# Ordering of the Pool engine's constant-mask construction, and the semaphores that track the zero fill of the expert row buffer

A Trainium2 kernel in raw Bass, reviewed for correctness before it was run.

## The reference

~~~python
import numpy as np
import jax
import jax.numpy as jnp
def _softmax(x, axis=-1):
    return jax.nn.softmax(x, axis=axis)
def _gelu(x):
    return jax.nn.gelu(x, approximate=True)
def _silu(x):
    return jax.nn.silu(x)
def _sigmoid(x):
    return jax.nn.sigmoid(x)
def _layernorm(x, axis=-1, eps=1e-05):
    m = jnp.mean(x, axis=axis, keepdims=True)
    v = jnp.var(x, axis=axis, keepdims=True)
    return (x - m) / jnp.sqrt(v + eps)
def _scatter_add(tgt, idx, src, axis=0):
    return tgt.at[idx].add(src)
def _segment_sum(src, seg, n):
    return jax.ops.segment_sum(src, seg, n)
kernel_name = 'mk_seq_preln_d1_jaxref_r8_daf3a8'
def setup_inputs(seed: int=0):
    np.random.seed(seed)
    _w = jnp.asarray
    def _L0_attn_setup():
        import jax, jax.numpy as jnp
        import numpy as np
        D_MODEL = 256
        N_HEADS = 16
        HEAD_DIM = D_MODEL // N_HEADS
        WINDOW = 32
        G = 16
        LN_EPS = 1e-05
        def _sparse_mask(T, dtype=jnp.float32):
            i = jnp.arange(T)[:, None]
            j = jnp.arange(T)[None, :]
            band = (j <= i) & (j >= i - WINDOW + 1)
            neg = jnp.array(-jnp.inf, dtype)
            mask = jnp.full((G + T, G + T), neg, dtype)
            mask = mask.at[:G, :].set(0.0)
            mask = mask.at[:, :G].set(0.0)
            mask = mask.at[G:, G:].set(jnp.where(band, jnp.array(0.0, dtype), neg))
            return mask
        key = jax.random.key(seed)
        ks = jax.random.split(key, 6)
        B, T, D = (2, 256, D_MODEL)
        s = 1.0 / np.sqrt(D)
        return {'x': jax.random.normal(ks[0], (B, T, D), jnp.float32), 'global_tokens': jax.random.normal(ks[1], (1, G, D), jnp.float32) * 0.02, 'ln_scale': jnp.ones((D,), jnp.float32), 'ln_bias': jnp.zeros((D,), jnp.float32), 'Wq': jax.random.normal(ks[2], (D, D), jnp.float32) * s, 'Wk': jax.random.normal(ks[3], (D, D), jnp.float32) * s, 'Wv': jax.random.normal(ks[4], (D, D), jnp.float32) * s, 'Wo': jax.random.normal(ks[5], (D, D), jnp.float32) * s}
    _L0_attn_in = _L0_attn_setup()
    def _L0_ffn_setup():
        import jax, jax.numpy as jnp
        import numpy as np
        TOP_K = 6
        CAP_FACTOR = 2
        def _shared_swiglu(x, wg, wu, wd):
            return jax.nn.silu(x @ wg.T) * (x @ wu.T) @ wd.T
        key = jax.random.key(seed)
        ks = jax.random.split(key, 8)
        B, S, D, E, F, FS = (4, 256, 256, 64, 176, 352)
        scale = jnp.float32(0.02)
        return {'hidden_states': jax.random.normal(ks[0], (B, S, D), jnp.float32), 'gate_w': jax.random.normal(ks[1], (E, D), jnp.float32) * scale, 'w_gate': jax.random.normal(ks[2], (E, F, D), jnp.float32) * scale, 'w_up': jax.random.normal(ks[3], (E, F, D), jnp.float32) * scale, 'w_down': jax.random.normal(ks[4], (E, D, F), jnp.float32) * scale, 'sh_gate': jax.random.normal(ks[5], (FS, D), jnp.float32) * scale, 'sh_up': jax.random.normal(ks[6], (FS, D), jnp.float32) * scale, 'sh_down': jax.random.normal(ks[7], (D, FS), jnp.float32) * scale}
    _L0_ffn_in = _L0_ffn_setup()
    _d = {'L0_attn_x': _L0_attn_in['x'], 'L0_attn_global_tokens': _L0_attn_in['global_tokens'], 'L0_attn_ln_scale': _L0_attn_in['ln_scale'], 'L0_attn_ln_bias': _L0_attn_in['ln_bias'], 'L0_attn_Wq': _L0_attn_in['Wq'], 'L0_attn_Wk': _L0_attn_in['Wk'], 'L0_attn_Wv': _L0_attn_in['Wv'], 'L0_attn_Wo': _L0_attn_in['Wo'], 'L0_ffn_gate_w': _L0_ffn_in['gate_w'], 'L0_ffn_w_gate': _L0_ffn_in['w_gate'], 'L0_ffn_w_up': _L0_ffn_in['w_up'], 'L0_ffn_w_down': _L0_ffn_in['w_down'], 'L0_ffn_sh_gate': _L0_ffn_in['sh_gate'], 'L0_ffn_sh_up': _L0_ffn_in['sh_up'], 'L0_ffn_sh_down': _L0_ffn_in['sh_down']}
    _x0 = _d['L0_attn_x']
    _d['L0_attn_x'] = jax.random.normal(jax.random.fold_in(jax.random.key(seed), 1), (1, 2048, 256), dtype=_x0.dtype)
    del _x0
    return _d
def reference(L0_attn_x, L0_attn_global_tokens, L0_attn_ln_scale, L0_attn_ln_bias, L0_attn_Wq, L0_attn_Wk, L0_attn_Wv, L0_attn_Wo, L0_ffn_gate_w, L0_ffn_w_gate, L0_ffn_w_up, L0_ffn_w_down, L0_ffn_sh_gate, L0_ffn_sh_up, L0_ffn_sh_down):
    def _L0_attn_ref(x, global_tokens, ln_scale, ln_bias, Wq, Wk, Wv, Wo):
        import jax, jax.numpy as jnp
        import numpy as np
        D_MODEL = 256
        N_HEADS = 16
        HEAD_DIM = D_MODEL // N_HEADS
        WINDOW = 32
        G = 16
        LN_EPS = 1e-05
        def _sparse_mask(T, dtype=jnp.float32):
            i = jnp.arange(T)[:, None]
            j = jnp.arange(T)[None, :]
            band = (j <= i) & (j >= i - WINDOW + 1)
            neg = jnp.array(-jnp.inf, dtype)
            mask = jnp.full((G + T, G + T), neg, dtype)
            mask = mask.at[:G, :].set(0.0)
            mask = mask.at[:, :G].set(0.0)
            mask = mask.at[G:, G:].set(jnp.where(band, jnp.array(0.0, dtype), neg))
            return mask
        B, T, D = x.shape
        residual = x
        mu = jnp.mean(x, axis=-1, keepdims=True)
        var = jnp.mean(jnp.square(x - mu), axis=-1, keepdims=True)
        xn = (x - mu) * jax.lax.rsqrt(var + LN_EPS) * ln_scale + ln_bias
        g = jnp.broadcast_to(global_tokens, (B, G, D))
        xg = jnp.concatenate([g, xn], axis=1)
        def proj(W):
            return (xg @ W.T).reshape(B, G + T, N_HEADS, HEAD_DIM)
        Q, K, V = (proj(Wq), proj(Wk), proj(Wv))
        scale = HEAD_DIM ** (-0.5)
        scores = jnp.einsum('bqhd,bkhd->bhqk', Q, K) * scale
        scores = scores + _sparse_mask(T, scores.dtype)[None, None]
        attn = jax.nn.softmax(scores, axis=-1)
        out = jnp.einsum('bhqk,bkhd->bqhd', attn, V).reshape(B, G + T, D)
        out = out[:, G:] @ Wo.T
        return out + residual
    def _L0_ffn_ref(hidden_states, gate_w, w_gate, w_up, w_down, sh_gate, sh_up, sh_down):
        import jax, jax.numpy as jnp
        import numpy as np
        TOP_K = 6
        CAP_FACTOR = 2
        def _shared_swiglu(x, wg, wu, wd):
            return jax.nn.silu(x @ wg.T) * (x @ wu.T) @ wd.T
        B, S, D = hidden_states.shape
        E = gate_w.shape[0]
        x = hidden_states.reshape(-1, D)
        N = x.shape[0]
        A = N * TOP_K
        C = CAP_FACTOR * ((A + E - 1) // E)
        scores = jax.nn.softmax(x @ gate_w.T, axis=-1)
        topk_w, topk_idx = jax.lax.top_k(scores, TOP_K)
        topk_w = topk_w / (topk_w.sum(-1, keepdims=True) + 1e-20)
        flat_e = topk_idx.reshape(-1)
        flat_w = topk_w.reshape(-1)
        order = jnp.argsort(flat_e)
        se = flat_e[order]
        st = order // TOP_K
        sw = flat_w[order]
        counts = jnp.bincount(flat_e, length=E)
        offsets = jnp.cumsum(counts) - counts
        pos = jnp.arange(A) - offsets[se]
        valid = pos < C
        pos_c = jnp.minimum(pos, C - 1)
        buf = jnp.zeros((E, C, D), x.dtype).at[se, pos_c].add(jnp.where(valid[:, None], x[st], jnp.zeros((), x.dtype)))
        g = jnp.einsum('ecd,efd->ecf', buf, w_gate)
        u = jnp.einsum('ecd,efd->ecf', buf, w_up)
        eo = jnp.einsum('ecf,edf->ecd', jax.nn.silu(g) * u, w_down)
        gathered = eo[se, pos_c] * (sw * valid.astype(sw.dtype))[:, None]
        y = jnp.zeros_like(x).at[st].add(gathered).reshape(B, S, D)
        return y + _shared_swiglu(hidden_states, sh_gate, sh_up, sh_down)
    x = L0_attn_x
    x = x + _L0_attn_ref(_layernorm(x, axis=-1), L0_attn_global_tokens, L0_attn_ln_scale, L0_attn_ln_bias, L0_attn_Wq, L0_attn_Wk, L0_attn_Wv, L0_attn_Wo)
    x = x + _L0_ffn_ref(_layernorm(x, axis=-1), L0_ffn_gate_w, L0_ffn_w_gate, L0_ffn_w_up, L0_ffn_w_down, L0_ffn_sh_gate, L0_ffn_sh_up, L0_ffn_sh_down)
    return x
_drawn_inputs = setup_inputs
def setup_inputs(seed=0):
    import zlib
    import numpy as np
    out = dict(_drawn_inputs(seed))
    spreads = {'L0_attn_ln_scale': (1.0, 0.2), 'L0_attn_ln_bias': (0.0, 0.1)}
    factors = {'L0_attn_global_tokens': 26.376,
     'L0_ffn_gate_w': 8.0,
     'L0_ffn_w_gate': 8.0,
     'L0_ffn_w_up': 8.0,
     'L0_ffn_w_down': 8.0,
     'L0_ffn_sh_gate': 5.791,
     'L0_ffn_sh_up': 5.729,
     'L0_ffn_sh_down': 5.73}
    for name, (base, spread) in spreads.items():
        noise = np.random.default_rng([zlib.crc32(name.encode()), seed]).standard_normal(out[name].shape)
        drawn = base * np.exp(spread * noise) if base else spread * noise
        out[name] = jnp.asarray(drawn.astype(out[name].dtype))
    for name, factor in factors.items():
        out[name] = (out[name] * factor).astype(out[name].dtype)
    return out
~~~

## The kernel before

This version failed with a data race:

~~~text
RaceCondition: Serialization hazard (Pool instruction with Q7 core 4 reading SBUF partitions 64-79 then Pool instruction with Q7 core 0 reading SBUF partitions 64-79): the earlier instruction is Pool instruction #25 and engine Pool is only synchronized with Pool instructions through #24 when the current instruction issues; two Q7 cores both reading, or both writing, the same 16 SBUF partitions at the same time can corrupt data and hang the Pool engine (seen on trn2 hardware). Make the Pool engine wait for the earlier instruction's completion before it issues the current one.
Earlier instruction:
I-6602 :  PL TensorScalarAffineSelect wait:S[cst]>=9 out=[dt.bfloat16@tri_set:[[128, 128], [1, 128]]] in=[R[Pool_zero], dt.bfloat16@tri_set:[[128, 128], [1, 128]]] base=0 pattern=[[1, 128]] channel_multiplier=-1 compare_op=AluOpType.is_gt fill_value=nan 
Current instruction:
I-6606 :  PL TensorScalarAffineSelect out=[dt.float32@mask_set+14336:[[224, 64], [112, 2], [1, 96]]] in=[R[Pool_val_-246811958_6607], dt.float32@mask_set+14336:[[224, 64], [112, 2], [1, 96]]] base=0 pattern=[[0, 2], [1, 96]] channel_multiplier=-1 compare_op=AluOpType.is_gt fill_value=nan  update:S[cst]++1
~~~

Parts that the change does not touch are left out, as marked.

~~~python
from contextlib import ExitStack
import concourse.bass as bass
from concourse import mybir
F32 = mybir.dt.float32
BF16 = mybir.dt.bfloat16
I32 = mybir.dt.int32
U32 = mybir.dt.uint32
ALU = mybir.AluOpType
ACT = mybir.ActivationFunctionType
AX = mybir.AxisListType
P = 128
T, D = 2048, 256
NT = T // P
DC = D // P
H, HD, G, WIN = 16, 16, 16, 32
BLK = 64
NB = P // BLK
WK = WIN + BLK
NK = WK + G
RG = 4
NJ = H // RG
HV = HD + 1
EX, TOPK, F, FS = 64, 6, 176, 352
CAP = 2 * ((T * TOPK + EX - 1) // EX)
MAIN = 256
TPE = CAP // P
FT = F - P
W1C = 2 * P + 64 + FT
META = D
ROW = 272
ZW = 2176
ZN = EX * P * ROW // (P * ZW)
LN_EPS = 1e-5
SM_SCALE = float(HD) ** -0.5
NEG = -1e30
BIG = 1 << 15
UN = 4
SG = 512
FC = 3
NQ = NT // 4
FSP = FC * P
# ... lines 42 to 62 left out
def build(nc, x, glob, ln_s, ln_b, wq, wk, wv, wo, gate, w1, w2, shg, shu, shd, out):
    rows = nc.dram_tensor("expert_rows", (EX * CAP, ROW), F32, kind="Internal").ap()
    acc_a = nc.dram_tensor("acc_a", (T + CAP, D), F32, kind="Internal").ap()
    acc_b = nc.dram_tensor("acc_b", (T + CAP, D), F32, kind="Internal").ap()
    with ExitStack() as ctx:
        def sb(name, shape, dt=F32):
            return ctx.enter_context(nc.sbuf_tensor(name, shape, dt))
        def sem(name):
            return ctx.enter_context(nc.semaphore(name))
        def sem2(name, n=2):
            return [sem(f"{name}{j}") for j in range(n)]
        PS = ctx.enter_context(nc.psum_tensor("PS", [P, 8, 512], F32))
# ... lines 75 to 79 left out
        ident = sb("ident", [P, P])
        tri = sb("tri", [P, P], BF16)
        ones = sb("ones", [P, P], BF16)
        mask = sb("mask", [P, NB, NK])
        parity = sb("parity", [P, 2])
        iota_e = sb("iota_e", [P, EX])
        token1 = sb("token1", [P, NT])
        spare1 = sb("spare1", [P, TPE])
        lns = sb("lns", [P, 2, DC])
        gT = sb("gT", [P, DC, G])
# ... lines 90 to 94 left out
        XN = sb("XN", [P, 2, D])
# ... lines 96 to 105 left out
        stats3 = sb("stats3", [P, 6])
        mv3 = sb("mv3", [P, 2])
        rstd3 = sb("rstd3", [P, 1])
        veps = sb("veps", [P, 1])
        power = sb("power", [P, NT])
        xnT = sb("xnT", [P, 2, DC, P])
        QT = sb("QT", [P, 2, DC, NB, 2, BLK])
        KW = sb("KW", [P, 2, DC, NB, NK])
        VS = sb("VS", [P, 2, H, HV])
        VW = sb("VW", [P, UN, NB, H, HV])
        SM = sb("SM", [P, 2, H, NK])
        smax = sb("smax", [P, 2, H])
        PT = sb("PT", [P, RG, NJ, P])
        rden = sb("rden", [P, H])
        AO = sb("AO", [P, 2, D])
        AOT = sb("AOT", [P, 2, DC, P])
        X1 = sb("X1", [P, NT, D])
        XR = sb("XR", [P, UN, ROW])
        X2T = sb("X2T", [P, 2, DC, P])
        gmax = sb("gmax", [P, 1])
        gexp = sb("gexp", [P, EX])
        gsum = sb("gsum", [P, 1])
        etop = sb("etop", [P, TOPK])
        esum = sb("esum", [P, 1])
        wsum = sb("wsum", [P, 1])
        winv = sb("winv", [P, 1])
        top = sb("top", [P, 8])
        topi = sb("topi", [P, 8], U32)
        hot = sb("hot", [P, 2, TOPK, EX], BF16)
        half = sb("half", [P, TOPK // 2, EX], BF16)
        hotp = sb("hotp", [P, TOPK, EX])
        M = sb("M", [P, 2, EX], BF16)
        Macc = sb("Macc", [P, EX], BF16)
        place = sb("place", [P, TOPK])
        over = sb("over", [P, TOPK])
        slotf = sb("slotf", [P, TOPK])
        slot = sb("slot", [P, UN, TOPK], I32)
        cmaxf = sb("cmaxf", [P, 1])
        cmax = sb("cmax", [P, 1], I32)
        TH = sb("TH", [P, FC, P])
        SG1 = sb("SG1", [P, FC, P])
        SH = sb("SH", [P, FC, P])
        W1 = sb("W1", [P, UN, DC, W1C])
        W2 = sb("W2", [P, UN, 2, D])
        XG = sb("XG", [P, UN, 2, ROW])
        XET = sb("XET", [P, 2, DC, MAIN])
        hit = sb("hit", [P, 2, TOPK])
        wsel = sb("wsel", [P, UN, 2])
        lost = sb("lost", [P, 2])
        dest = sb("dest", [P, UN, 2], I32)
        SL = sb("SL", [P, 2, 2, MAIN])
        HE = sb("HE", [P, 2, 2, MAIN])
        YE = sb("YE", [P, UN, 2, D])
        zero = sb("zero", [P, ZW])
        gkv_loaded, wq_loaded = sem("gkv_loaded"), sem("wq_loaded")
        ln_loaded, wog_loaded = sem("ln_loaded"), sem("wog_loaded")
        w2_clear = sem("w2_clear")
        ident_ready, mask_ready = sem("ident_ready"), sem("mask_ready")
        sh_loaded = sem("sh_loaded")
        init_done = sem("init_done")
        dconst = sem("dconst")
        zero_ready, tile_zeroed, tiles_zeroed = sem("zero_ready"), sem("tile_zeroed"), sem("tiles_zeroed")
        glob_done, glob_evac = sem("glob_done"), sem("glob_evac")
        x_loaded = sem2("x_loaded", 4)
        dve_l = sem("dve_l")
        norm_ready = sem("norm_ready")
        stat1, var1_ready, xn_ready = sem("stat1"), sem("var1_ready"), sem("xn_ready")
        tr_done, xt_evac, aot_evac = sem("tr_done"), sem("xt_evac"), sem("aot_evac")
        qk_done, qk_evac = sem("qk_done"), sem("qk_evac")
        vo_done, v_evac, x1_ready = sem("vo_done"), sem("v_evac"), sem("x1_ready")
        vw_loaded = sem2("vw_loaded", UN)
        s_done, s_read = sem("s_done"), sem("s_read")
        max_ready, exp_ready = sem("max_ready"), sem("exp_ready")
        pt_done, pt_evac, pv_done = sem("pt_done"), sem("pt_evac"), sem("pv_done")
        ao_ready, x2_ready = sem("ao_ready"), sem("x2_ready")
        var_ready, rstd_ready = sem("var_ready"), sem("rstd_ready")
        x2t_done, x2t_evac = sem("x2t_done"), sem("x2t_evac")
        gp_done = sem("gp_done")
        gmax_ready, gexp_ready, topi_ready = sem("gmax_ready"), sem("gexp_ready"), sem("topi_ready")
        choice_ready, wts_ready = sem("choice_ready"), sem("wts_ready")
        m_ready, macc_ready = sem("m_ready"), sem("macc_ready")
        pos_read = sem("pos_read")
        token_ready = sem("token_ready")
        slot_ready, slot_stored = sem("slot_ready"), sem2("slot_stored", UN)
        cnt_done, cmax_ready = sem("cnt_done"), sem("cmax_ready")
        routed = sem("routed")
        g_done, u_done = sem("g_done"), sem("u_done")
        tanh_ready, sg_ready = sem("tanh_ready"), sem("sg_ready")
        sh_mul, shd_done, sh_add = sem("sh_mul"), sem("shd_done"), sem("sh_add")
        a_ready, b_ready = sem("a_ready"), sem("b_ready")
        ew_loaded = sem2("ew_loaded", UN)
        idx_ready = sem("idx_ready")
        xg_loaded = sem2("xg_loaded", UN)
        dve_e = sem("dve_e")
        et_done, et_evac = sem("et_done"), sem("et_evac")
        gu_done, gt_done = sem("gu_done"), sem("gt_done")
        silu_ready, h_ready = sem("silu_ready"), sem("h_ready")
        dn_done, y_ready = sem("dn_done"), sem("y_ready")
        y_stored = sem2("y_stored", UN)
        out_stored, out_summed = sem("out_stored"), sem("out_summed")
        cst = sem("cst")
        S_ps = PS[:, 0:4, 0:NJ * NK].rearrange("p g (j k) -> p g j k", j=NJ)
        SM_v = SM[:, :, :, :].rearrange("p t (g j) k -> p t g j k", g=RG)
        PT_ps = PS[0:NK, 0:4, :].rearrange("p g (j q) -> p g j q", j=NJ)
        AOT_ps = PS[:, 4, 0:D].rearrange("p (c q) -> p c q", c=DC)
        XT_ps = PS[:, 4, D:2 * D].rearrange("p (c q) -> p c q", c=DC)
        O_ps = PS[:, 4, 0:H * HV].rearrange("p (h v) -> p h v", h=H)
        X2T_ps = PS[:, 5, 0:D].rearrange("p (c q) -> p c q", c=DC)
        gate_ps = PS[:, 5, D:D + EX]
        pos_ps = PS[:, 5, D + EX:D + 2 * EX]
        cnt_ps = PS[:, 5, D + 2 * EX:D + 3 * EX]
        down_ps = PS[:, 6, 0:D]
        V_ps = PS[:, 6, 0:D]
        WO_ps = PS[:, 6, D:2 * D]
        u_ps = PS[:, 6, 0:FSP].rearrange("p (f t) -> p f t", f=FC)
        Q_ps = PS[:, 7, 0:D].rearrange("p (c q) -> p c q", c=DC)
        K_ps = PS[:, 7, D:2 * D].rearrange("p (c q) -> p c q", c=DC)
        g_ps = PS[:, 7, 0:FSP].rearrange("p (f t) -> p f t", f=FC)
        LB, LP, LC, LD, LE, LF = 1, 2, 3, 4, 5, 6
        def steps(step):
            for j in range(NT + LF):
                step(j)
        def live(b):
# ... lines 229 to 241 left out
        TAIL = (4, 7)
        NE = 3
        ctx.enter_context(nc.allow_low_precision(reason="whole numbers up to 16"))
        block = ctx.enter_context(nc.Block())
        def zero_piece(engine, t, k):
            dst = rows.rearrange("(e t p) r -> t e (p r)", t=TPE, p=P)[t].rearrange("e (h w) -> e h w", h=2)
            return engine.dma_start(dst[:, :, k * ZW:(k + 1) * ZW], zero[:, :])
        @block.sync
        def _(sp):
# ... lines 251 to 263 left out
            def weights(e, j):
                sp.dma_start(W1[:, j], w1[bass.ds(e, 1)].rearrange("e p c n -> p (e c) n")).then_inc(ew_loaded[j], 16)
                sp.dma_start(W2[:, j, 0, :], w2[bass.ds(e, 1), 0:P].rearrange("e p n -> p (e n)")).then_inc(ew_loaded[j], 16)
                sp.dma_start(W2[0:FT, j, 1, :], w2[bass.ds(e, 1), P:F].rearrange("e p n -> p (e n)")).then_inc(ew_loaded[j], 16)
            slots = rows.rearrange("(e t p) r -> e p t r", t=TPE, p=P)
            def expert_rows(e, j, first, nt):
                sp.dma_start(XG[:, j, 0:nt, :], slots[bass.ds(e, 1), :, first:first + nt, :].rearrange("e p t r -> p (e t) r"))\
                  .then_inc(xg_loaded[j], 16)
            def step(s):
                a, e2 = s, s - LF
                if live(a):
# ... lines 275 to 277 left out
                    v = a % UN
                    sp.dma_start(VW[WIN:WK, v, 0], VS[0:BLK, a % 2]).then_inc(vw_loaded[v], 16)
                    sp.dma_start(VW[0:WK, v, 1], VS[BLK - WIN:P, a % 2]).then_inc(vw_loaded[v], 16)
                    if a > 0:
                        sp.dma_start(VW[0:WIN, v, 0], VS[P - WIN:P, 1 - a % 2]).then_inc(vw_loaded[v], 16)
                if s == LC:
                    na = (T + CAP) // P * D // 4
                    sp.wait_ge(zero_ready, 1)
                    sp.dma_start(acc_a.rearrange("(p n) d -> p (n d)", p=P).rearrange("p (n w) -> p n w", w=na),
                                 zero[:, 0:na].unsqueeze(1).broadcast_to([P, 4, na])).then_inc(a_ready, 16)
# ... lines 288 to 316 left out
            with sp.If(most > MAIN):
                with sp.Fori(0, EX // UN) as i:
                    for j in range(UN):
                        hold(sp, idx_ready, i * UN + (EX - UN + j + 1))
                        hold(sp, dn_done, i * UN + (EX - UN + j + 1))
                        expert_rows(i * UN + j, j, n0, TPE - n0)
                        weights(i * UN + j, j)
                sp.wait_ge(ew_loaded[0], 48)
# ... lines 325 to 332 left out
        def _(pe):
# ... lines 334 to 338 left out
            for d in range(DC):
                mm = pe.matmul(PS[WK:NK, 7, 0:D], gT[:, d, :], wv_s[:, d, :], start=(d == 0), stop=(d == DC - 1),
                               tile_position=(0, WK))
            mm.then_inc(glob_done, 1)
            def step(s):
                a, b1, b2, c, d1, d2, e1, e2 = (s - k for k in (0, LB, LP, LC, LD, LE, LE, LF))
                if live(b1):
# ... lines 346 to 350 left out
                    for half in range(2):
                        for k in range(DC):
                            for w in range(NB):
                                for g in (2 * half, 2 * half + 1):
                                    r = slice(32 * g, 32 * g + 32)
                                    mm = pe.matmul(S_ps[:, g, NB * k + w, :],
                                                   QT[r, b1 % 2, k, w].rearrange("p e q -> p (e q)"),
                                                   KW[r, b1 % 2, k, w, :], start=True, stop=True)
# ... lines 359 to 436 left out
                if live(d2):
# ... lines 438 to 440 left out
                    if not live(d1):
                        pe.wait_ge(gexp_ready, NT)
                        pe.wait_ge(topi_ready, NT)
                        pe.wait_ge(pos_read, d2)
                    pe.matmul(pos_ps, tri[:, :], M[:, d2 % 2, :], start=True, stop=False)
                    mm = pe.matmul(pos_ps, ones[:, :], Macc[:, :], start=False, stop=True)
                if live(d1) or live(d2):
# ... lines 448 to 474 left out
                if live(b2):
# ... lines 476 to 479 left out
                    for n in range(RG):
                        pe.wait_ge(pt_evac, RG * b2 + n + 1)
                        for k in range(DC):
                            for e in range(2):
                                h = 8 * k + 2 * n + e
                                for q in range(NB):
                                    mm = pe.matmul(O_ps[q * BLK:(q + 1) * BLK, h, :],
                                                   PT[0:NK, n, NB * k + q, e * BLK:(e + 1) * BLK],
                                                   VW[0:NK, b2 % UN, q, h, :], start=True, stop=True)
                        mm.then_inc(pv_done, 1)
# ... lines 490 to 498 left out
                def rows_t(e):
                    pe.wait_ge(xg_loaded[e.slot], e.turn(16, 16 + base * 16 // UN))
                    if base or not e.first(2):
                        pe.wait_ge(et_evac, e.times(1, base - 1))
                    for t in range(nt):
                        for d in range(DC):
                            mm = pe.transpose(PS[:, e.odd, d * MAIN + t * P:d * MAIN + (t + 1) * P],
                                              XG[:, e.slot, t, d * P:(d + 1) * P], ident[:, :])
                    mm.then_inc(et_done, 1)
                def hidden(e):
                    j, q = e.slot, e.odd
                    pe.wait_ge(ew_loaded[j], e.turn(48, 48 + base * 48 // UN))
                    pe.wait_ge(et_evac, e.times(1, base + 1))
                    if base or not e.first(2):
                        pe.wait_ge(h_ready, e.times(2, 2 * base - 2))
                    for u in range(2):
                        for d in range(DC):
                            mm = pe.matmul(PS[:, 2 + q, u * MAIN:u * MAIN + n], W1[:, j, d, u * P:(u + 1) * P],
                                           XET[:, q, d, 0:n], start=(d == 0), stop=(d == DC - 1))
                    mm.then_inc(gu_done, 1)
                    for d in range(DC):
                        mm = pe.matmul(PS[0:W1C - 2 * P, TAIL[q], 0:n], W1[:, j, d, 2 * P:W1C], XET[:, q, d, 0:n],
                                       start=(d == 0), stop=(d == DC - 1))
                    mm.then_inc(gt_done, 1)
                def down(e):
                    j, q = e.slot, e.odd
                    pe.wait_ge(h_ready, e.times(2, 2 * base + 2))
                    if base or not e.first(2):
                        pe.wait_ge(y_ready, e.times(1, base - 1))
                    for t in range(nt):
                        pe.matmul(PS[:, 5 + q, t * D:(t + 1) * D], HE[:, q, 0, t * P:(t + 1) * P], W2[:, j, 0, :],
                                  start=True, stop=False)
                        mm = pe.matmul(PS[:, 5 + q, t * D:(t + 1) * D], HE[:, q, 1, t * P:(t + 1) * P],
                                       W2[:, j, 1, :], start=False, stop=True)
                    mm.then_inc(dn_done, 1)
                def step(e):
                    if has(e + 1):
                        hidden(e + 1)
                    if has(e + 2):
                        rows_t(e + 2)
                    down(e)
                rows_t(Step(0))
                rows_t(Step(1))
                hidden(Step(0))
                in_flight(pe, step)
            experts(0, MAIN // P)
            with pe.If(most > MAIN):
                experts(EX, TPE - MAIN // P)
                pe.wait_ge(cmax_ready, 1)
            with pe.Else():
                pe.wait_ge(cmax_ready, 1)
        @block.scalar
        def _(act):
            chunk = "(c p) n -> p c n"
            for dst, src in ((gT, glob), (wk_s, wk), (wv_s, wv)):
                act.dma_start(dst[:, :, :], src.rearrange(chunk, p=P)).then_inc(gkv_loaded, 16)
            act.dma_start(wq_s[:, :, :], wq.rearrange(chunk, p=P)).then_inc(wq_loaded, 16)
            act.wait_ge(ident_ready, 1)
            act.activation(etop[:, 0:1], power[:, 0:1], ACT.Exp)
            act.wait_ge(zero_ready, 1)
            for k in range(ZN):
                zero_piece(act, 0, k).then_inc(tile_zeroed, 16)
            act.wait_ge(dconst, 2)
            def normalise(a):
                if a in (0, NQ):
                    act.wait_ge(norm_ready, 1 if a == 0 else 2)
                if a >= 2:
                    act.wait_ge(tr_done, a - 1)
                act.activation(XN[:, a % 2, :], X1[:, a, :], ACT.Identity,
                               bias=shift1[:, a:a + 1], scale=scale1[:, a:a + 1]).then_inc(xn_ready, 1)
            normalise(0)
            act.wait_ge(glob_done, 1)
            gk = PS[:, 6, 0:DC * G].rearrange("p (c g) -> p c g", c=DC)
            for t in range(UN):
                for k in range(NB):
                    if t < 2:
                        act.copy(KW[:, t, :, k, WK:NK], gk)
                    a = act.copy(VW[WK:NK, t, k, :, 0:HD], PS[WK:NK, 7, 0:D].rearrange("p (h v) -> p h v", h=H))
            a.then_inc(glob_evac, 1)
            def exps(b, g):
                act.wait_ge(max_ready, 2 * b + g // 2 + 1)
                for k in range(NJ):
                    h = NJ * g + k
                    i = act.activation(SM[:, b % 2, h], SM[:, b % 2, h], ACT.Exp, bias=smax[:, b % 2, h:h + 1])
                i.then_inc(exp_ready, 1)
            def pt_copies(b, first):
                for n in (first, first + 1):
                    act.wait_ge(pt_done, RG * b + n + 1)
                    if b > 0:
                        act.wait_ge(pv_done, RG * (b - 1) + n + 1)
                    act.copy(PT[0:NK, n], PT_ps[:, n]).then_inc(pt_evac, 1)
            def step(s):
                a, b1, b2, c, d1, d2, e1 = (s - k for k in (0, LB, LP, LC, LD, LE, LE))
                if live(d1):
                    act.wait_ge(x2t_done, d1 + 1)
                    if d1 >= 2:
                        act.wait_ge(u_done, d1 - 1)
                    act.copy(X2T[:, d1 % 2], X2T_ps).then_inc(x2t_evac, 1)
                if live(e1):
                    act.wait_ge(g_done, e1 + 1)
                    if e1 > 0:
                        act.wait_ge(sg_ready, e1)
                    act.activation(TH[:, :, :], g_ps, ACT.Tanh, scale=0.5).then_inc(tanh_ready, 1)
                if live(c):
                    act.wait_ge(tr_done, c + LC + 1)
                    if c >= 2:
                        act.wait_ge(vo_done, c + LC - 1)
                    act.copy(AOT[:, c % 2], AOT_ps).then_inc(aot_evac, 1)
                if live(a):
                    act.wait_ge(tr_done, a + 1)
                    if a >= 2:
                        act.wait_ge(vo_done, a - 1)
                        act.wait_ge(qk_done, a - 1)
                    if a == 0:
                        act.wait_ge(ln_loaded, 32)
                    for k in range(DC):
                        i = act.activation(xnT[:, a % 2, k, :], XT_ps[:, k, :], ACT.Identity,
                                           bias=lns[:, 1, k:k + 1], scale=lns[:, 0, k:k + 1])
                    i.then_inc(xt_evac, 1)
                if live(b2):
                    pt_copies(b2, 0)
                if live(b1):
                    exps(b1, 0)
# ... lines 622 to 640 left out
                if live(a):
# ... lines 642 to 644 left out
                    for e in range(2):
                        act.mul(QT[:, a % 2, :, :, e, :], Q_ps.rearrange("p c (k q) -> p c k q", k=NB), parity[:, e:e + 1])
                    if a == 0:
                        act.copy(KW[:, 0, :, 0, 0:WIN], KW[:, 1, :, 1, WK - WIN:WK])
                    else:
                        act.wait_ge(qk_evac, a)
                        act.copy(KW[:, a % 2, :, 0, 0:WIN], KW[:, 1 - a % 2, :, 1, WK - WIN:WK])
                    act.copy(KW[:, a % 2, :, 0, WIN:WK], K_ps[:, :, 0:BLK])
                    act.copy(KW[:, a % 2, :, 1, 0:WK], K_ps[:, :, BLK - WIN:P]).then_inc(qk_evac, 1)
                if live(b1):
                    exps(b1, 1)
# ... lines 656 to 687 left out
            with act.If(most > MAIN):
                experts(EX, TPE - MAIN // P)
                act.wait_ge(cmax_ready, 1)
            with act.Else():
                act.wait_ge(cmax_ready, 1)
        @block.vector
        def _(dve):
            dve.memset(KW[:, :, :, :, :], 0.0)
            dve.memset(VS[:, :, :, HD:HV], 1.0)
            dve.memset(VW[WK:NK, :, :, :, HD:HV], 1.0)
            dve.memset(VW[0:WIN, 0, 0], 1.0)
            dve.memset(zero[:, :], 0.0).then_inc(zero_ready, 1)
            dve.wait_ge(ident_ready, 1)
            dve.tensor_reduce(parity[:, :], ident[:, :].rearrange("p (b e d) -> p e b d", e=2, d=HD), AX.XY, ALU.add)\
# ... lines 702 to 742 left out
            def step(s):
                b1, b2, c, d1, d2, e1, e2 = (s - k for k in (LB, LP, LC, LD, LE, LE, LF))
                if live(b1):
                    if b1 == 0:
                        dve.wait_ge(mask_ready, 1)
                        mk = mask[:, :, :].unsqueeze(1).broadcast_to([P, DC, NB, NK])
                    else:
                        mk = mask[:, 1, :].unsqueeze(1).broadcast_to([P, NJ, NK])
                    for g in range(RG):
                        if g % 2 == 0:
# ... lines 753 to 758 left out
                        dve.scalar_tensor_tensor(out=sm, in0=sp_, scalar=SM_SCALE,
                                                 in1=mk,
                                                 op0=ALU.mult, op1=ALU.add).then_inc(s_read, 1)
                if live(e2):
# ... lines 763 to 803 left out
                if live(d2):
                    link(dve.tensor_reduce(place[:, :], hotp[:, :, :], AX.X, ALU.add))
                    link(dve.tensor_scalar(over[:, :], place[:, :], float(CAP - 1), float(BIG), ALU.is_gt, ALU.mult))
                    link(dve.scalar_tensor_tensor(out=slotf[:, :], in0=XR[:, d2 % UN, META:META + TOPK], scalar=float(CAP),
                                                  in1=place[:, :], op0=ALU.mult, op1=ALU.add))
# ... lines 809 to 880 left out
                def products(e):
                    q = e.odd
                    dve.wait_ge(silu_ready, e.times(2, 2 * base + 1))
                    if base or not e.first(2):
                        dve.wait_ge(dn_done, e.times(1, base - 1))
                    dve.tensor_tensor(HE[:, q, 0, 0:n], SL[:, q, 0, 0:n], PS[:, 2 + q, MAIN:MAIN + n], ALU.mult)\
                       .then_inc(h_ready, 1)
                    dve.wait_ge(silu_ready, e.times(2, 2 * base + 2))
                    dve.tensor_tensor(HE[0:FT, q, 1, 0:n], SL[0:FT, q, 1, 0:n], PS[64:64 + FT, TAIL[q], 0:n], ALU.mult)\
                       .then_inc(h_ready, 1)
                def step(e):
                    if has(e + 1):
                        products(e + 1)
                    if has(e + 2):
                        rows_t(e + 2)
                    if has(e + 1):
                        choices(e + 1)
                rows_t(Step(0))
                rows_t(Step(1))
                choices(Step(0))
                products(Step(0))
                in_flight(dve, step)
            experts(0, MAIN // P, 0)
            with dve.If(most > MAIN):
                experts(EX, TPE - MAIN // P, MAIN // P)
                dve.wait_ge(cmax_ready, 1)
            with dve.Else():
                dve.wait_ge(cmax_ready, 1)
        @block.gpsimd
        def _(pool):
            count = [0]
            def link(ins):
                count[0] += 1
                ins.then_inc(cst, 1)
                pool.wait_ge(cst, count[0])
            pool.memset(power[:, :], -0.5)
            link(pool.memset(ident[:, :], 0.0))
            pool.affine_select(out=ident[:, :], in_=ident[:, :], compare_op=ALU.not_equal, fill=1.0, base=0,
                               pattern=[[-1, P]], channel_multiplier=1).then_inc(ident_ready, 1)
            pool.iota(iota_e[:, :], pattern=[[1, EX]], base=0, channel_multiplier=0, allow_small_or_imprecise_dtypes=True)
            pool.iota(token1[:, :], pattern=[[P, NT]], base=1, channel_multiplier=1, allow_small_or_imprecise_dtypes=True)
            pool.iota(spare1[:, :], pattern=[[P, TPE]], base=T + 1, channel_multiplier=1,
                      allow_small_or_imprecise_dtypes=True).then_inc(init_done, 1)
            def norms(first, n):
                r = slice(first, first + n)
                mean, var, p = mv1[:, r, 0], mv1[:, r, 1], power[:, 0:n]
                pool.wait_ge(var1_ready, first + n)
                link(pool.tensor_scalar(vt1[:, r], var, LN_EPS, None, ALU.add))
                pool.tensor_scalar(neg1[:, r], mean, -1.0, None, ALU.mult)
                link(pool.tensor_tensor(rt1[:, r], vt1[:, r], p, ALU.pow))
                link(pool.tensor_tensor(vt1[:, r], var, rt1[:, r], ALU.mult))
                link(pool.tensor_tensor(vt1[:, r], vt1[:, r], rt1[:, r], ALU.mult))
                link(pool.tensor_scalar(vt1[:, r], vt1[:, r], LN_EPS, None, ALU.add))
                link(pool.tensor_tensor(rt2[:, r], vt1[:, r], p, ALU.pow))
                pool.tensor_tensor(res_shift[:, r], neg1[:, r], rt1[:, r], ALU.mult)
                link(pool.tensor_tensor(scale1[:, r], rt1[:, r], rt2[:, r], ALU.mult))
                pool.tensor_scalar(res_scale[:, r], rt1[:, r], 1.0, None, ALU.add)
                pool.tensor_tensor(shift1[:, r], neg1[:, r], scale1[:, r], ALU.mult).then_inc(norm_ready, 1)
            norms(0, NQ)
            pool.memset(tri[:, :], 1.0)
            link(pool.memset(mask[:, :, :], 0.0))
            pool.affine_select(out=tri[:, :], in_=tri[:, :], compare_op=ALU.is_gt, fill=0.0, base=0,
                               pattern=[[1, P]], channel_multiplier=-1)
            for e in range(2):
                mk = mask[e * BLK:(e + 1) * BLK, :, 0:WK]
                at = pool.affine_select(out=mk, in_=mk, compare_op=ALU.is_gt, fill=NEG, base=0,
                                        pattern=[[0, NB], [1, WK]], channel_multiplier=-1)
            link(at)
            for e in range(2):
                mk = mask[e * BLK:(e + 1) * BLK, :, 0:WK]
                at = pool.affine_select(out=mk, in_=mk, compare_op=ALU.is_ge, fill=NEG, base=WIN,
                                        pattern=[[0, NB], [-1, WK]], channel_multiplier=1)
            link(at)
            pool.memset(mask[:, 0, 0:WIN], NEG).then_inc(mask_ready, 1)
            pool.wait_ge(zero_ready, 1)
            for k in range(ZN // 2):
                zero_piece(pool, 1, k).then_inc(tiles_zeroed, 16)
            norms(NQ, NT - NQ)
            for k in range(ZN // 2, ZN):
                zero_piece(pool, 1, k).then_inc(tiles_zeroed, 16)
            def step(s):
                c, d1, d2 = s - LC, s - LD, s - LE
                if live(c):
                    pool.wait_ge(var_ready, c + 1)
                    if c > 0:
                        pool.wait_ge(x2_ready, c)
                    pool.tensor_tensor(rstd3[:, :], veps[:, :], power[:, 0:1], ALU.pow).then_inc(rstd_ready, 1)
                if c * 2 in range(ZN):
                    for k in (2 * c, 2 * c + 1):
                        zero_piece(pool, 2, k).then_inc(tiles_zeroed, 16)
                if live(d1):
                    if d1 >= UN:
                        pool.wait_ge(slot_stored[d1 % UN], 96 * (d1 // UN))
                    pool.tensor_copy(XR[:, d1 % UN, META + 2 * TOPK:META + 2 * TOPK + 1], token1[:, d1:d1 + 1])\
                        .then_inc(token_ready, 1)
                if live(d2):
                    pool.wait_ge(gp_done, d2 + 2)
                    pool.wait_ge(m_ready, d2 + 1)
                    if d2 > 0:
                        pool.wait_ge(macc_ready, d2)
                    pool.tensor_tensor(Macc[:, :], Macc[:, :], M[:, d2 % 2, :], ALU.add).then_inc(macc_ready, 1)
                    if d2 == 0:
                        pool.wait_ge(tile_zeroed, 16 * ZN)
                    if d2 in (1, 2):
                        pool.wait_ge(tiles_zeroed, 16 * ZN * d2)
                    pool.wait_ge(slot_ready, d2 + 1)
                    pool.wait_ge(wts_ready, d2 + 1)
                    pool.wait_ge(token_ready, d2 + 1)
                    for k in range(TOPK):
                        pool.indirect_dma_start(rows, bass.IndirectOffsetOnAxis(ap=slot[:, d2 % UN, k:k + 1], axis=0),
                                                XR[:, d2 % UN, :], None, bounds_check=EX * CAP - 1,
                                                oob_is_err=False).then_inc(slot_stored[d2 % UN], 16)
            steps(step)
            for t in range(UN):
                pool.wait_ge(slot_stored[t], 96 * NT // UN)
            pool.sem_inc(routed, 1)
            pool.wait_ge(cmax_ready, 1)
            most = pool.value_load(cmax[0:1, 0:1], min_val=0, max_val=T)
            def added(e, target, nt, base):
                for t in range(nt):
                    pool.indirect_dma_start(target, bass.IndirectOffsetOnAxis(ap=dest[:, e.slot, t:t + 1], axis=0),
                                            YE[:, e.slot, t, :], None, bounds_check=T + CAP - 1, oob_is_err=True,
                                            compute_op=ALU.add).then_inc(y_stored[e.slot], 16)
            def main(e):
                hold(pool, y_ready, e.times(1, 1))
                hold(pool, idx_ready, e.times(1, 1))
                last = e.i is None and e.off == EX - 1
                if not e.first(2):
                    before = e - 1 if last else e - 2
                    hold(pool, y_stored[before.slot], before.turn(16 * n0, 16 * n0))
                added(e, acc_b if e.odd and not last else acc_a, n0, 0)
            def rest(e):
                hold(pool, y_ready, e.times(1, EX + 1))
                hold(pool, idx_ready, e.times(1, EX + 1))
                if not e.first():
                    before = e - 1
                    hold(pool, y_stored[before.slot], before.turn(16 * n1, 16 * n1 + 16 * n0 * EX // UN))
                added(e, acc_a, n1, EX)
            n0 = MAIN // P
            n1 = TPE - n0
            pool.wait_ge(a_ready, 16)
            pool.wait_ge(b_ready, 16 * (1 + T // SG))
            in_flight(pool, main)
            for j in range(UN):
                pool.wait_ge(y_stored[j], 16 * n0 * EX // UN)
            with pool.If(most > MAIN):
                in_flight(pool, rest)
                for j in range(UN):
                    pool.wait_ge(y_stored[j], 16 * (n0 + n1) * EX // UN)
                pool.wait_ge(out_stored, 16)
            with pool.Else():
                pool.wait_ge(out_stored, 16)
            pool.dma_start(out.rearrange("(q r) d -> q (r d)", r=8), acc_a[0:T, :].rearrange("(q r) d -> q (r d)", r=8),
                           accum_op=ALU.add, max_dma_last_dim=8192).then_inc(out_summed, 16)
            pool.wait_ge(out_summed, 16)
def kernel(**inputs):
    import numpy as _np
    import concourse.bacc as _bacc
    from concourse import mybir as _mybir
    from concourse.bass_utils import run_bass_kernel_spmd as _run
    a = {k: _np.asarray(v) for k, v in inputs.items()}
    wg = a["L0_ffn_w_gate"].transpose(0, 2, 1)
    wu = a["L0_ffn_w_up"].transpose(0, 2, 1)
    w1 = _np.zeros((EX, D, W1C), wg.dtype)
    w1[:, :, 0:P] = wg[:, :, 0:P]
    w1[:, :, P:2 * P] = wu[:, :, 0:P]
# ... lines 1047 to 1059 left out
    for name, v in data:
        v = _np.ascontiguousarray(v)
        arrays[f"in_{name}"] = v
        args.append(nc.dram_tensor(f"in_{name}", v.shape, _mybir.dt.from_np(v.dtype), kind="ExternalInput").ap())
    args.append(nc.dram_tensor("out", (T, D), F32, kind="ExternalOutput").ap())
# ... lines 1065 to 1068 left out
~~~

## The change

The Pool engine builds the triangular matrix `tri` and the banded attention `mask` with affine selects. Each select now waits for its own completion before the next issues, so half-partition selects never overlap an instruction that another Q7 core serves on the same partitions. The zero fill of `expert_rows` now has one semaphore per 128-slot tile of an expert. A routing step therefore waits for exactly the tile that its scatter can first reach.

~~~diff
--- before.py
+++ after.py
@@ -163,9 +163,9 @@
         ident_ready, mask_ready = sem("ident_ready"), sem("mask_ready")
         sh_loaded = sem("sh_loaded")
         init_done = sem("init_done")
         dconst = sem("dconst")
-        zero_ready, tile_zeroed, tiles_zeroed = sem("zero_ready"), sem("tile_zeroed"), sem("tiles_zeroed")
+        zero_ready, tile_zeroed = sem("zero_ready"), sem2("tile_zeroed", TPE)
         glob_done, glob_evac = sem("glob_done"), sem("glob_evac")
         x_loaded = sem2("x_loaded", 4)
         dve_l = sem("dve_l")
         norm_ready = sem("norm_ready")
@@ -556,9 +556,9 @@
             act.wait_ge(ident_ready, 1)
             act.activation(etop[:, 0:1], power[:, 0:1], ACT.Exp)
             act.wait_ge(zero_ready, 1)
             for k in range(ZN):
-                zero_piece(act, 0, k).then_inc(tile_zeroed, 16)
+                zero_piece(act, 0, k).then_inc(tile_zeroed[0], 16)
             act.wait_ge(dconst, 2)
             def normalise(a):
                 if a in (0, NQ):
                     act.wait_ge(norm_ready, 1 if a == 0 else 2)
@@ -938,27 +938,23 @@
                 pool.tensor_tensor(shift1[:, r], neg1[:, r], scale1[:, r], ALU.mult).then_inc(norm_ready, 1)
             norms(0, NQ)
             pool.memset(tri[:, :], 1.0)
             link(pool.memset(mask[:, :, :], 0.0))
-            pool.affine_select(out=tri[:, :], in_=tri[:, :], compare_op=ALU.is_gt, fill=0.0, base=0,
-                               pattern=[[1, P]], channel_multiplier=-1)
+            link(pool.affine_select(out=tri[:, :], in_=tri[:, :], compare_op=ALU.is_gt, fill=0.0, base=0,
+                                    pattern=[[1, P]], channel_multiplier=-1))
             for e in range(2):
                 mk = mask[e * BLK:(e + 1) * BLK, :, 0:WK]
-                at = pool.affine_select(out=mk, in_=mk, compare_op=ALU.is_gt, fill=NEG, base=0,
-                                        pattern=[[0, NB], [1, WK]], channel_multiplier=-1)
-            link(at)
-            for e in range(2):
-                mk = mask[e * BLK:(e + 1) * BLK, :, 0:WK]
-                at = pool.affine_select(out=mk, in_=mk, compare_op=ALU.is_ge, fill=NEG, base=WIN,
-                                        pattern=[[0, NB], [-1, WK]], channel_multiplier=1)
-            link(at)
+                link(pool.affine_select(out=mk, in_=mk, compare_op=ALU.is_gt, fill=NEG, base=0,
+                                        pattern=[[0, NB], [1, WK]], channel_multiplier=-1))
+                link(pool.affine_select(out=mk, in_=mk, compare_op=ALU.is_ge, fill=NEG, base=WIN,
+                                        pattern=[[0, NB], [-1, WK]], channel_multiplier=1))
             pool.memset(mask[:, 0, 0:WIN], NEG).then_inc(mask_ready, 1)
             pool.wait_ge(zero_ready, 1)
             for k in range(ZN // 2):
-                zero_piece(pool, 1, k).then_inc(tiles_zeroed, 16)
+                zero_piece(pool, 1, k).then_inc(tile_zeroed[1], 16)
             norms(NQ, NT - NQ)
             for k in range(ZN // 2, ZN):
-                zero_piece(pool, 1, k).then_inc(tiles_zeroed, 16)
+                zero_piece(pool, 1, k).then_inc(tile_zeroed[1], 16)
             def step(s):
                 c, d1, d2 = s - LC, s - LD, s - LE
                 if live(c):
                     pool.wait_ge(var_ready, c + 1)
@@ -966,9 +962,9 @@
                         pool.wait_ge(x2_ready, c)
                     pool.tensor_tensor(rstd3[:, :], veps[:, :], power[:, 0:1], ALU.pow).then_inc(rstd_ready, 1)
                 if c * 2 in range(ZN):
                     for k in (2 * c, 2 * c + 1):
-                        zero_piece(pool, 2, k).then_inc(tiles_zeroed, 16)
+                        zero_piece(pool, 2, k).then_inc(tile_zeroed[2], 16)
                 if live(d1):
                     if d1 >= UN:
                         pool.wait_ge(slot_stored[d1 % UN], 96 * (d1 // UN))
                     pool.tensor_copy(XR[:, d1 % UN, META + 2 * TOPK:META + 2 * TOPK + 1], token1[:, d1:d1 + 1])\
@@ -978,12 +974,10 @@
                     pool.wait_ge(m_ready, d2 + 1)
                     if d2 > 0:
                         pool.wait_ge(macc_ready, d2)
                     pool.tensor_tensor(Macc[:, :], Macc[:, :], M[:, d2 % 2, :], ALU.add).then_inc(macc_ready, 1)
-                    if d2 == 0:
-                        pool.wait_ge(tile_zeroed, 16 * ZN)
-                    if d2 in (1, 2):
-                        pool.wait_ge(tiles_zeroed, 16 * ZN * d2)
+                    if d2 < TPE:
+                        pool.wait_ge(tile_zeroed[d2], 16 * ZN)
                     pool.wait_ge(slot_ready, d2 + 1)
                     pool.wait_ge(wts_ready, d2 + 1)
                     pool.wait_ge(token_ready, d2 + 1)
                     for k in range(TOPK):
~~~

## The check

The check is the build for the chip, then a run in the instruction-level simulator with its race detector on. The run must end, and the outputs must be finite and agree with the reference within bounds. The ways it can end:

A. it passes
B. a data race: two accesses to the same memory (SBUF, PSUM or DRAM) that nothing orders, a PSUM bank conflict among them
C. a semaphore race: a wait that different increments can meet, or an increment or clear that is not ordered with a wait and can change what the wait sees
D. deadlock or hang: instructions wait on each other for ever, whether the build finds the cycle, the simulator stops, or the run times out
E. NaN or inf turns up in an output or on the way
F. wrong values: finite, but they differ from the reference by more than the check allows
G. a read of memory that was never written or still holds another tile's data, or an access out of bounds
H. the build refuses the kernel: no space, an operand or instruction that the hardware rules do not allow, or a check of the builder such as low-precision accumulation
I. the chip stops the program with an error

## The review, before the run

**Pool core overlap (the reported failure).** The race report shows that an instruction starting at partition 64 has core 0 read partitions 64-79, while a 128-partition instruction uses core 4 there. Each change between full-height and half-height instructions therefore needs a completed wait.

- `memset(tri)` is followed by `link(pool.memset(mask...))`. The report's "synchronized through #24" shows that such a wait covers earlier Pool instructions as well.
- The `tri` select is now wrapped in `link`, so it has finished before any half-height select issues.
- All four mask selects are linked one by one. The full-height `pool.memset(mask[:, 0, 0:WIN], NEG)` comes after the last of them has finished.
- Every other Pool compute instruction shown takes all 128 partitions, among them `norms`, the iotas, `rstd3`, the `XR` copy and `Macc`. Each core stays on its own partitions there.

`link` increments `cst` by one and waits for `count[0]`. Only Pool touches `cst` in the visible code, so the extra links shift increment and wait together. No cycle arises, because Pool waits only for an instruction it has already issued.

**Mask values after reordering.** The first select keeps `k > p` and the second keeps `WIN + p - k >= 0`, which gives `p+1 <= k <= p+32`. With keys starting 32 before the block, that is the reference's 32-wide causal band. Both selects fill with NEG, so grouping them by `e` instead of by condition changes nothing. The `NK - WK = 16` global columns stay zero.

**Readers.** DVE waits for `mask_ready` before its first use of `mask`. That increment follows completion of `tri` as well. PE's read of `tri` comes many steps later, after DVE has produced `M` and the score reads, so the ordering is transitive.

**Zero-fill semaphores.** CAP = 384, TPE = 3 and ZN = 64·128·272/(128·2176) = 8.

- `tile_zeroed[0]`: 8 ACT DMAs give 128.
- `tile_zeroed[1]`: 4 + 4 Pool DMAs give 128.
- `tile_zeroed[2]`: two pieces at each of c = 0..3 (s = 3..6) give 128.
- Waits: `pool.wait_ge(tile_zeroed[d2], 16 * ZN)` is 128 for d2 = 0, 1, 2, at s = 5, 6, 7.

Every piece of tile 2 is issued by s = 6, before its wait at s = 7, so Pool cannot block itself. With the old shared counter, all tile-2 pieces were in flight at the d2 = 1 wait for 128, so they could have satisfied it in place of tile 1. The split closes that, and each wait now asks for the full total of its semaphore.

**Is waiting for one tile enough?** A token chooses an expert at most once. After routing tile d2, a place is therefore below 128·(d2+1), which reaches only zeroed tiles 0..d2. Overflow adds BIG = 32768, beyond 24576 rows, and the bounds check drops it.

**Other counts.** `slot_stored` receives 96 per step in four rotating slots. The final wait of 384 matches 4 turns. The reuse wait `96 * (d1 // UN)` precedes the next increments on that semaphore. `gp_done >= d2 + 2` matches the one extra step in which only d1 is live.

**Accumulates.** Even experts wait for e-2 on `acc_a` and odd ones on `acc_b`. The last expert goes to `acc_a` and waits for e-1. Within one expert, tokens and spare rows should be distinct, though the `dest` computation is not shown.

**Build.** `sem2("tile_zeroed", TPE)` adds one semaphore; the total is about 100 of the 256 on the core, of which some are reserved. Shapes and memory are unchanged.

**Least trusted place.** The earlier run stopped at an early Pool instruction, so that run shows nothing about the later body. The unseen waits around `XG`, `W1`/`W2`, `acc_b` and the rotating DMA semaphores could still hold a race. Another doubt is the unlinked `Macc` add just before indirect DMAs on the same engine. No visible line there puts two cores on one partition group.

A 0.74, B 0.10, C 0.06, D 0.03, E 0.01, F 0.03, G 0.01, H 0.01, I 0.01

Forecast: A.

## The result

The version passed the check. It also gave the right result on a Trainium2 chip.

## Why

**The select that starts at partition 64.** The earlier run names the fault. The earlier instruction was the select on `tri_set`, over 128 partitions. The current one wrote `mask_set+14336` over 64 partitions. A partition of `mask` holds `NB * NK` = 224 elements, so 14336 is partition 64, the `e = 1` select.

An instruction that starts there gives partitions 64-79 to core 0. The full-height `tri` select gives them to core 4. Pool was synchronised only through #24, so nothing held the second select back.

The new code wraps the `tri` select in `link(...)`, which adds one to `cst` and makes Pool wait for the total. Every mask select now issues after it has finished. The `e = 0` selects start at partition 0, so their cores match the full-height split. They do not have the shift that the report names.

**The return to full height.** `pool.memset(mask[:, 0, 0:WIN], NEG)` covers all 128 partitions again, so cores 4-7 return to rows that cores 0-3 have just served. The last `link` in the loop, on the `e = 1` `is_ge` select, stands between them. An unlinked last select would bring back the same overlap, as two writes; not run. The old code also had a `link(at)` there.

**The mask values.** The two conditions keep `p + 1 <= k <= p + WIN`, and both selects fill with `NEG`. Running both per half, instead of one condition over both halves, leaves the result unchanged. DVE reads only after `dve.wait_ge(mask_ready, 1)`, which follows all four linked selects.

**The zero fill.** ZN is 64·128·272 / (128·2176) = 8, so each tile receives 8·16 = 128 increments.

- `tile_zeroed[0]`: eight pieces from ACT.
- `tile_zeroed[1]`: four pieces before and four after the second `norms`.
- `tile_zeroed[2]`: two pieces at each of c = 0 to 3, which are steps 3 to 6.

The waits `pool.wait_ge(tile_zeroed[d2], 16 * ZN)` stand at steps 5, 6 and 7. Each asks for the full total of its own semaphore, so only all eight pieces of that tile can satisfy it. All tile-2 pieces are issued before step 7, so Pool does not wait for a DMA it has yet to issue.

In the old code the wait at d2 = 1 was for 128 on a counter that all 16 pieces of tiles 1 and 2 raised. All 16 had been issued by step 6, so increments from tile 2 could stand in for tile 1. The Trainium skill ("DMA: Bandwidth & Descriptors") describes this for DMAs in flight on one semaphore.

**Why one tile suffices.** A token picks an expert at most once, so a place after tile d2 is below 128·(d2 + 1). The scatter at d2 = 0 stays in tile 0, at d2 = 1 in tiles 0 and 1, and CAP = 384 ends at tile 2. For a larger place `over` is `BIG` = 32768, past the last row index 24575; the line that adds it to the slot is not shown. Waiting for a lower tile than the scatter reaches would leave a late zero write free to erase a row; not run.

**What the evidence does not settle.** The select ordering and the semaphore split came together. The earlier run stopped at the selects, so no run shows whether the old shared counter would have been reported. By reading, the `link` on `tri` alone removes the reported overlap; that version was not run either. Nothing shown says whether the pass took the `most > MAIN` branch.

## On a chip

A simulator pass leaves open how DMA and engine timing fall on silicon; here a run on a Trainium2 chip also gave the right result, which covers the timings that occurred there and not all of them. That unordered Q7 cores are a real chip hazard rests on the tool message ("seen on trn2 hardware"), and that early DMA completions can fill a shared count rests on a skill page. Nothing shown says how often the chip run was repeated.

## The review in hindsight

The forecast was right. Two steps decided it. The first applied the report's core-to-partition rule to every Pool instruction around the selects, up to "The full-height `pool.memset(mask[:, 0, 0:WIN], NEG)` comes after the last of them has finished." The second counted 128 increments for each zero-fill semaphore and placed the last tile-2 piece at s = 6, before its wait at s = 7.

One statement is too broad: "Each change between full-height and half-height instructions therefore needs a completed wait." A half-height instruction that starts at partition 0 keeps cores 0-3 on the partitions they own in a full-height one. Among these selects it is the start at partition 64 that moves the cores. The report names the select at offset 14336 = 64·224, not the `e = 0` select issued before it. The broader rule was stricter than needed, so it did not harm the verdict.

The review was also right to note that the earlier run, stopped early, says nothing about the later body. It kept 0.26 for the other outcomes.

## What to carry to other kernels

When Pool instructions with different start partitions touch the same SBUF partitions, even in different tensors, work out which Q7 core serves each 16-partition group in both. Where the cores differ, make Pool wait for the earlier instruction's completion, on the way into the shifted range and on the way out. When several groups of DMAs are in flight on one semaphore, a wait for a partial count does not say which group has landed. Give each group its own semaphore and wait for its full total.
